# A change to a kernel

A Trainium2 kernel in raw Bass. Each change is traced through the code before it is run; then its result is given, and at the end why.

## The inputs

From the reference program:

~~~python
kernel_name = 'mk_conv_seq_d2_conv_nchw256_cc1be4'
~~~

The reference program's inputs, by name, type and shape:

~~~text
x: float32 [32, 256, 32, 32]
L0_conv_Wg: float32 [128, 256]
L0_conv_bg: float32 [128]
L0_conv_Wth: float32 [128, 256]
L0_conv_bth: float32 [128]
L0_conv_Wph: float32 [128, 256]
L0_conv_bph: float32 [128]
L0_conv_Ww: float32 [256, 128]
L0_conv_bw: float32 [256]
L0_conv_gamma: float32 [256]
L0_conv_beta: float32 [256]
L1_conv_weights: float32 [256, 256, 3, 3]
L1_conv_gamma: float32 [256]
L1_conv_beta: float32 [256]
~~~

## The kernel

This version passes the check below. Parts that the changes do not touch are left out, as marked.

~~~python
from contextlib import ExitStack
import concourse.bass as bass
from concourse import mybir
fp32 = mybir.dt.float32
fp16 = mybir.dt.float16
bf16 = mybir.dt.bfloat16
fp8 = mybir.dt.float8e4
u8 = mybir.dt.uint8
i16 = mybir.dt.int16
ALU = mybir.AluOpType
ACT = mybir.ActivationFunctionType
AX = mybir.AxisListType
P = 128
B, C, H, W = 32, 256, 32, 32
IC = C // 2
N = H * W
KT = C // P
HALF = 512
NH = N // HALF
NT = N // P
NQ = 4
QW = N // NQ
RH = H // NH
HP, WP = H + 2, W + 2
TAPS = 9
WJ = W // 2
PLANES = 4
PLANE_ORDER = (1, 2, 0, 3)
# ... lines 29 to 34 stand in the diff
W_S, TH_S, PH_S, G_S, Y_S, WW_S = 2.0**10, 2.0**6, 2.0**6, 2.0**6, 2.0**8, 2.0**9
TH_F = TH_S / W_S
G_F = G_S / W_S
SCORE_F = 1.0 / (TH_S * PH_S)
Y_F = Y_S / G_S
WY_F = 1.0 / (Y_S * WW_S)
def wait_count(eng, sem, value):
    if isinstance(value, int) and value <= 0:
        return
    eng.wait_ge(sem, value)
def wait_alone(eng, sem, value):
    wait_count(eng, sem, value)
    if not isinstance(value, int):
        eng.sem_inc(carrier[eng.engine], 1)
carrier = {}
def pairs(eng, first, last, emit, peel_front, peel_back, unroll=2):
    for b in range(first, first + peel_front):
        emit(b, b % unroll, b // unroll)
    lo, hi = first + peel_front, last + 1 - peel_back
    assert (hi - lo) % unroll == 0
    if hi > lo:
        with eng.Fori(0, (hi - lo) // unroll) as turn:
            for u in range(unroll):
                b = lo + u
                emit(turn * unroll + b, b % unroll, turn + b // unroll)
    for b in range(hi, last + 1):
        emit(b, b % unroll, b // unroll)
def build(nc, x, wgT, wthT, wphT, wwT, bg, bth, bph, bw, gamma0, beta0, w_cin, w_cout, gamma1, beta1, out):
    with ExitStack() as ctx:
        ctx.enter_context(nc.allow_non_contiguous_dma(reason="columns of parameters"))
        def sb(name, shape, dt, stack=ctx):
            return stack.enter_context(nc.sbuf_tensor(name, shape, dt))
        def sem(name):
            return ctx.enter_context(nc.semaphore(name))
        y_dram = nc.dram_tensor("y_scratch", [B, P, 2, N], fp16, kind="Internal").ap()
        z_dram = nc.dram_tensor("z_scratch", [B, KT, P, N], fp32, kind="Internal").ap()
# ... lines 71 to 73 left out
        wproj = sb("wproj", [P, 3, KT, 2, IC], fp16)
        ww16 = sb("ww16", [P, 2, C], fp16)
        wu = sb("wu", [P, KT, 3, PLANES, C], fp8)
        b_ic = sb("b_ic", [P, 3], fp32)
        b_ics = sb("b_ics", [P, 3], fp32)
        ch0 = sb("ch0", [P, 3, KT], fp32)
        ch1 = sb("ch1", [P, 2, KT], fp32)
# ... lines 81 to 87 stand in the diff
        a0 = sb("a0", [P, KT], fp32)
        c0 = sb("c0", [P, KT], fp32)
# ... lines 90 to 100 stand in the diff
        x32 = sb("x32", [P, 2, KT, N], fp32, pa)
        x16 = sb("x16", [P, 2, 2, KT, N], fp16, pa)
        t32 = sb("t32", [P, 2, HALF], fp32, pa)
        tp16 = sb("tp16", [P, 2, 2, 2, N], fp16, pa)
        g16 = sb("g16", [P, 2, 2, NT, IC], fp16, pa)
        negmax = sb("negmax", [P, 2], fp32, pa)
        shift = sb("shift", [P, 2], fp32, pa)
# ... lines 108 to 113 stand in the diff
        p16_lo = p16[:, :, 1].bitcast(bf16)
        pT_part = (pT[:, 0:NT], pT[:, NT:2 * NT].bitcast(bf16))
        def x_part(par, a, c, cols):
# ... lines 117 to 126 stand in the diff
        tout = zb.ap().rearrange("p a k n -> p (a k) n")
        psum = ctx.enter_context(nc.psum_tensor("psum", [P, 8, HALF], fp32))
        S = [psum[:, 0:2, :], psum[:, 2:4, :]]
        YB = [psum[:, 4, 0:QW], psum[:, 5, 0:QW]]
        M = [psum[:, 6, :], psum[:, 7, :]]
        w_loaded, b_loaded, wc_loaded = sem("w_loaded"), sem("b_loaded"), sem("wc_loaded")
        whi_ready, wlo_ready, bias_ready, conv_w_ready, alpha_ready = (
            sem("whi_ready"), sem("wlo_ready"), sem("bias_ready"), sem("conv_w_ready"), sem("alpha_ready"))
        x_loaded, xh_ready, xl_ready = [sem(f"x_loaded{i}") for i in range(2)], sem("xh_ready"), sem("xl_ready")
        x_first, warm_ready = sem("x_first"), sem("warm_ready")
        g_done, gh_ready, gl_ready = sem("g_done"), sem("gh_ready"), sem("gl_ready")
        tp_done, t32_ready, tph_ready, tpl_ready = sem("tp_done"), sem("t32_ready"), sem("tph_ready"), sem("tpl_ready")
        s_done, max_ready, shift_ready, exp_done = sem("s_done"), sem("max_ready"), sem("shift_ready"), sem("exp_done")
        recip_ready, phi_ready, plo_ready = (
            sem("recip_ready"), sem("p_hi_ready"), sem("p_lo_ready"))
# ... lines 142 to 148 stand in the diff
        xb_loaded = [sem(f"xb_loaded{i}") for i in range(2)]
        yb_loaded = [sem(f"yb_loaded{i}") for i in range(2)]
        z_stored = [sem(f"z_stored{i}") for i in range(2)]
        v_stored = [sem(f"v_stored{i}") for i in range(2)]
        z_kept, v_dve, v_pool = sem("z_kept"), sem("v_dve"), sem("v_pool")
        wyb_done, z_ready, sign_ready = sem("wyb_done"), sem("z_ready"), sem("sign_ready")
        conv_done = [sem(f"conv_done{o}") for o in range(KT)]
        conv_stats = [sem(f"conv_stats{o}") for o in range(KT)]
        m_copied = [sem(f"m_copied{o}") for o in range(KT)]
        uv_ready = [sem(f"uv_ready{o}") for o in range(KT)]
# ... lines 159 to 164 stand in the diff
            carrier[e.engine] = sem(f"waited_{e.engine.name}")
        block = ctx.enter_context(nc.Block())
        def phase_a(eng, emit):
            pairs(eng, -2, B, emit, peel_front=4, peel_back=5)
        def in_batch(b, low=0, high=B - 1):
            return not isinstance(b, int) or low <= b <= high
        Y_EVAC = {0: (-1, 1), 2: (-1, 2), 4: (-1, 3), 6: (0, 0)}
        Y_RUN = {0: (-1, 2), 2: (-1, 3), 4: (0, 0), 6: (0, 1)}
        X_SPLIT = {3: (0, 0), 5: (0, 1), 7: (0, 2), 0: (-1, 3)}
        X_SPLIT_LO = {4: (0, 0), 6: (0, 1), 0: (-1, 2), 1: (-1, 3)}
        def wcols(part, parts):
            return slice(part * TAPS * C // parts, (part + 1) * TAPS * C // parts)
        def transform(eng, plane, par):
            d = [img[:, par, :, 1:1 + H, k:k + W - 1:2] for k in range(4)]
            left, right, op = ((d[0], d[2], ALU.subtract), (d[1], d[2], ALU.add),
                               (d[2], d[1], ALU.subtract), (d[1], d[3], ALU.subtract))[plane]
# ... lines 181 to 193 stand in the diff
            eng.dma_start(x32[:, 0, 0], x_v[0, :, 0]).then_inc(x_first, 16)
            eng.dma_start(x32[:, 0, 1], x_v[0, :, 1]).then_inc(x_loaded[0], 16)
            for i, w in enumerate((wthT, wphT, wgT)):
                eng.dma_start(wst[:, i], w.rearrange("(k p) i -> p k i", p=P)).then_inc(w_loaded, 16)
            eng.dma_start(wwst[:, :], wwT).then_inc(w_loaded, 16)
            for i, v in enumerate((bth, bph, bg)):
                eng.dma_start(b_ic[:, i:i + 1], v.rearrange("(p a) -> p a", a=1)).then_inc(b_loaded, 16)
            for i, v in enumerate((bw, gamma0, beta0)):
                eng.dma_start(ch0[:, i], v.rearrange("(k p) -> p k", p=P)).then_inc(b_loaded, 16)
            for i, v in enumerate((gamma1, beta1)):
                eng.dma_start(ch1[:, i], v.rearrange("(k p) -> p k", p=P)).then_inc(b_loaded, 16)
# ... lines 205 to 207 left out
            def load_y(b, par):
                eng.dma_start(yb[:, par], y_dram[b]).then_inc(yb_loaded[par], 16)
            def turn(b, par, _):
                for t in range(NT):
                    bt, nt = (b, t - 1) if t else (b - 1, NT - 1)
                    if in_batch(bt):
                        wait_alone(eng, plo_ready, NT * bt + nt + 1)
                        wait_alone(eng, y_done, NQ * (bt - 1) + nt // 2 + 1)
                        eng.dma_start_transpose(
                            pT[:, :, nt * P:(nt + 1) * P],
                            p16[:, nt % RING].rearrange("p a n -> p (a n)")).then_inc(pT_ready[nt], 16)
# ... lines 219 to 224 stand in the diff
                    if isinstance(b, int) and (b, t) == (-1, 3):
                        eng.dma_start(wconv[:, :, :], w_cin.rearrange("(k p) n -> p k n", p=P)).then_inc(wc_loaded, 16)
                    if isinstance(b, int) and b == B - 4 and t >= 4:
                        k, cols = (t - 4) // 2, wcols((t - 4) % 2, 2)
                        eng.wait_ge(conv_w_ready, 4)
                        eng.dma_start(wconv[:, k, cols], w_cout[k * P:(k + 1) * P, cols]).then_inc(wcout_loaded, 16)
                    if isinstance(b, int) and b in (B - 3, B - 2) and t == 2:
# ... lines 232 to 237 left out
            def turn_b1(b, par, n):
# ... lines 239 to 249 left out
                if in_batch(b - 1, 0, B - 3):
                    wait_alone(eng, v_dve, 2 * b)
                    wait_alone(eng, v_pool, 2 * b)
                    eng.dma_start(v_dram[b - 1], v8[:, 1 - par].rearrange("p a k h w -> p (a k h w)").bitcast(u8)).then_inc(
# ... lines 254 to 259 left out
            def load_z(b, r, half):
                eng.dma_start(zin[:, r], z_dram[b, half]).then_inc(z_loaded[r], 16)
            def load_v(b, par):
                eng.dma_start(v8[:, par].rearrange("p a k h w -> p (a k h w)").bitcast(u8), v_dram[b]).then_inc(
                    v_loaded[par], 16)
            for half in range(KT):
                first = half * B
# ... lines 267 to 291 stand in the diff
                    k = NT * b + t
                    if t >= 4 and in_batch(b + 1):
                        j = t - 4
                        eng.wait_ge(tph_ready, 4 * (b + 1) + j + 1)
                        cols = slice((j % 2) * HALF, (j % 2 + 1) * HALF)
                        eng.tensor_tensor(tp16[:, 1 - par, j // 2, 1, cols], t32[:, j % 2],
                                          tp16[:, 1 - par, j // 2, 0, cols], ALU.subtract).then_inc(tpl_ready, 1)
                    if in_batch(b):
                        eng.wait_ge(max_ready, k + 1)
                        wait_alone(eng, exp_done, k - 1)
                        eng.tensor_scalar(shift[:, t % 2:t % 2 + 1], negmax[:, t % 2:t % 2 + 1],
                                          SCORE_F, None, ALU.mult).then_inc(shift_ready, 1)
                    if t in X_SPLIT_LO and in_batch(b + 2 + X_SPLIT_LO[t][0]):
                        db, c = X_SPLIT_LO[t]
                        xp, cols = (par + db) % 2, slice((c % 2) * HALF, (c % 2 + 1) * HALF)
                        if isinstance(b, int) and b + 2 + db == 0 and c % 2:
                            continue
                        eng.wait_ge(xh_ready, 4 * (b + 2 + db) + c + 1)
                        eng.tensor_tensor(x_part(xp, 1, c // 2, cols), x32[:, xp, c // 2, cols],
                                          x_part(xp, 0, c // 2, cols), ALU.subtract).then_inc(xl_ready, 1)
                    if t - 1 in Y_EVAC and in_batch(b + Y_EVAC[t - 1][0]):
                        db, q = Y_EVAC[t - 1]
                        yp, cols = (par + db) % 2, slice(q * QW, (q + 1) * QW)
                        eng.wait_ge(yh_ready, NQ * (b + db) + q + 1)
# ... lines 316 to 322 stand in the diff
            for row in (0, HP - 1):
                eng.memset(v8[:, :, :, :, row, :].rearrange("p r a k w -> p (r a k) w"), 0.0).then_inc(border_ready, 1)
            def sums(half, i):
                eng.wait_ge(m_copied[half], 2 * i + 2)
                wait_count(eng, s_ready[half], 2 * i)
                eng.tensor_tensor(mm[:, 2], mm[:, 0], mm[:, 1], ALU.add).then_inc(uv_ready[half], 1)
                eng.tensor_tensor(mm[:, 3], mm[:, 0], mm[:, 1], ALU.subtract).then_inc(
                    uv_ready[half], 1)
            def turn_b1(b, par, n):
                if in_batch(b - 1):
                    wait_count(eng, v_stored[1 - par], 16 * (n - 1 + par))
                    wait_count(eng, conv_done[0], PLANES * (b - 2))
# ... lines 335 to 342 left out
        def _(eng):
            eng.wait_ge(warm_ready, 1)
            eng.activation(warm[:, 1:2], warm[:, 0:1], ACT.Exp)
            def turn(b, par, n):
                for t in range(NT):
                    k = NT * b + t
                    bt, nt = (b, t - 1) if t else (b - 1, NT - 1)
                    if isinstance(b, int) and (b, t) == (-1, 1):
# ... lines 351 to 354 left out
                        eng.activation(ww16[:, 0], wwst[:, :], ACT.Copy, scale=WW_S).then_inc(whi_ready, 1)
                    if 1 <= t <= 2 and in_batch(b):
                        eng.wait_ge(g_done, 2 * b + t)
                        wait_count(eng, y_done, NQ * (b - 1))
                        eng.activation(g16[:, par, 0, 4 * t - 4:4 * t].rearrange("p a i -> p (a i)"), M[t - 1], ACT.Copy,
                                       scale=G_F).then_inc(gh_ready, 1)
                    if 3 <= t <= 6 and in_batch(b + 1):
                        j = t - 3
                        if isinstance(b, int) and b == -1 and j == 0:
                            eng.wait_ge(bias_ready, 1)
                        eng.wait_ge(tp_done, 4 * (b + 1) + j + 1)
                        wait_count(eng, tpl_ready, 4 * (b + 1) + j - 1)
                        eng.activation(t32[:, j % 2], M[j % 2], ACT.Identity, bias=b_ics[:, j // 2:j // 2 + 1],
                                       scale=TH_F).then_inc(t32_ready, 1)
# ... lines 369 to 377 stand in the diff
                        bo = bt if nt >= RING else bt - 1
                        wait_count(eng, pT_ready[(nt - RING) % NT], 16 * (bo + 1))
                        eng.activation(p16[:, nt % RING, 0], p32[:, nt % 2], ACT.Copy,
                                       scale=rden[:, nt % 2:nt % 2 + 1]).then_inc(phi_ready, 1)
                    if t in X_SPLIT and in_batch(b + 2 + X_SPLIT[t][0]):
                        db, c = X_SPLIT[t]
                        xp, cols = (par + db) % 2, slice((c % 2) * HALF, (c % 2 + 1) * HALF)
                        first_image = isinstance(b, int) and b + 2 + X_SPLIT[t][0] == 0
                        if first_image and c == 0:
                            eng.wait_ge(x_first, 16)
                        elif c == (2 if first_image else 0):
                            wait_count(eng, g_done, 2 * (b + 1))
                            eng.wait_ge(x_loaded[xp], 16 * (n + 2 + db))
                        eng.activation(x_part(xp, 0, c // 2, cols), x32[:, xp, c // 2, cols], ACT.Copy).then_inc(xh_ready, 1)
                    if in_batch(b):
                        eng.wait_ge(shift_ready, k + 1)
                        wait_count(eng, plo_ready, k - 1)
                        eng.activation(p32[:, t % 2], S[t % 2].rearrange("p a n -> p (a n)"), ACT.Exp,
                                       bias=shift[:, t % 2:t % 2 + 1], scale=SCORE_F,
                                       accum_out=den[:, t % 2:t % 2 + 1]).then_inc(exp_done, 1)
                    if isinstance(b, int) and b == 1 and t >= 4:
                        k, cols = (t - 4) // 2, wcols((t - 4) % 2, 2)
# ... lines 400 to 412 left out
            def turn_b1(b, par, n):
                if in_batch(b - 2):
                    copy_m(0, b - 2, [psum[:, 4 + a] for a in range(PLANES)])
                if in_batch(b):
                    for i in range(4):
                        o, h = i // 2, i % 2
                        if i == 0:
                            wait_count(eng, v_dve, 2 * (b - 1))
                            wait_count(eng, v_pool, 2 * (b - 1))
                        wait_alone(eng, z_ready, 4 * b + i + 1)
                        eng.activation(img[:, par, o, 1 + h * RH:1 + (h + 1) * RH, 1:1 + W],
                                       zb[:, par, o, h * HALF:(h + 1) * HALF].rearrange("p (r w) -> p r w", w=W),
                                       ACT.Sign, bias=c0[:, o:o + 1], saturate=False).then_inc(sign_ready, 1)
# ... lines 426 to 428 left out
            for half in range(KT):
                first = half * B
                eng.wait_ge(var_ready, 2 + half)
                eng.activation(fold[:, 1, half:half + 1, 1], fold[:, 1, half:half + 1, 0], ACT.Sqrt).then_inc(sqrt_ready, 1)
# ... lines 433 to 439 stand in the diff
                    if half == 0:
                        copy_m(1, i, [psum[:, 4 * (r % 2) + a] for a in range(PLANES)])
                output_turns(eng, half, turn_out)
        @block.vector
        def _(eng):
            steps = [0]
            def chain(ins):
                steps[0] += 1
                ins.then_inc(dve_step, 1)
                eng.wait_ge(dve_step, steps[0])
            for c in (1, 3):
                cols = slice((c % 2) * HALF, (c % 2 + 1) * HALF)
                eng.wait_ge(xh_ready, c + 1)
# ... lines 453 to 464 left out
            eng.tensor_scalar(b_ics[:, 2:3], b_ic[:, 2:3], Y_S, None, ALU.mult).then_inc(bias_ready, 1)
            def weight_step(i):
# ... lines 467 to 470 left out
                if step < 2:
                    chain(eng.tensor_copy(wu[:, k, :, 3 * step], g[2 * step]))
                elif step == 2:
                    chain(eng.tensor_tensor(wsum[:, 0], g[0], g[2], ALU.add))
                elif step < 5:
                    chain(eng.tensor_tensor(wsum[:, step - 2], wsum[:, 0], g[1], ALU.subtract if step == 4 else ALU.add))
# ... lines 477 to 486 stand in the diff
                    bt, nt = (b, t - 1) if t else (b - 1, NT - 1)
                    if in_batch(bt):
                        eng.wait_ge(exp_done, k)
                        eng.reciprocal(rden[:, nt % 2:nt % 2 + 1], den[:, nt % 2:nt % 2 + 1]).then_inc(recip_ready, 1)
                    if 2 <= t <= 3 and in_batch(b):
                        j = t - 2
                        eng.wait_ge(gh_ready, 2 * b + j + 1)
                        eng.scalar_tensor_tensor(g16[:, par, 1, 4 * j:4 * j + 4].rearrange("p a i -> p (a i)"), M[j], G_F,
                                                 g16[:, par, 0, 4 * j:4 * j + 4].rearrange("p a i -> p (a i)"),
                                                 op0=ALU.mult, op1=ALU.subtract).then_inc(gl_ready, 1)
                    if t >= 4 and in_batch(b + 1):
                        j = t - 4
                        eng.wait_ge(t32_ready, 4 * (b + 1) + j + 1)
                        if j == 0:
                            wait_count(eng, s_done, NT * b)
                        eng.tensor_copy(tp16[:, 1 - par, j // 2, 0, (j % 2) * HALF:(j % 2 + 1) * HALF],
                                        t32[:, j % 2]).then_inc(tph_ready, 1)
# ... lines 504 to 517 stand in the diff
                        eng.tensor_reduce(negmax[:, t % 2:t % 2 + 1], S[t % 2].rearrange("p a n -> p (a n)"),
                                          AX.X, ALU.max, negate=True).then_inc(max_ready, 1)
                    if in_batch(bt):
                        eng.wait_ge(phi_ready, k)
# ... lines 522 to 527 stand in the diff
                            weight_step(place)
                        elif place < WEIGHT_STEPS + KT * 4:
                            k, part = (place - WEIGHT_STEPS) // 4, (place - WEIGHT_STEPS) % 4
                            eng.wait_ge(wcout_loaded, 64)
# ... lines 532 to 566 stand in the diff
                for e in range(2):
                    eng.wait_ge(uv_ready[half], 2 * i + e + 1)
                    wait_alone(eng, conv_done[half], PLANES * i + 3 + e)
                    eng.tensor_tensor(pairs_of[:, :, :, e], mm[:, 2 + e].rearrange("p (r j) -> p r j", j=WJ),
                                      banks[PLANE_ORDER[2 + e]].rearrange("p (r j) -> p r j", j=WJ),
                                      ALU.subtract if e else ALU.add).then_inc(s_ready[half], 1)
                eng.wait_ge(s_ready[half], 2 * i + 2)
                for h in range(NH):
                    eng.bn_stats(stats1[:, half, NH * b + h], s_all[:, b, h * HALF:(h + 1) * HALF]).then_inc(
                        conv_stats[half], 1)
            def turn_b1(b, par, n):
                if in_batch(b - 1):
                    wait_count(eng, v_stored[1 - par], 16 * (n - 1 + par))
                    wait_count(eng, conv_done[0], PLANES * (b - 2))
# ... lines 581 to 585 left out
                if in_batch(b):
                    for i in range(4):
# ... lines 588 to 595 left out
                        cols = slice(h * HALF, (h + 1) * HALF)
                        eng.scalar_tensor_tensor(zb[:, par, o, cols], psum[:, i], a0[:, o:o + 1], xb[:, par, o, cols],
                                                 op0=ALU.mult, op1=ALU.add).then_inc(z_ready, 1)
                if in_batch(b - 2):
                    results(0, b - 2, b - 2, [psum[:, 4 + a] for a in range(PLANES)])
            b1_turns(eng, turn_b1, B + 1)
# ... lines 602 to 623 stand in the diff
                    eng.tensor_tensor(tout[:, r], tout[:, r], z, ALU.add).then_inc(out_ready, 1)
                    if half == 0:
                        results(1, i, b, [psum[:, 4 * (r % 2) + a] for a in range(PLANES)])
                output_turns(eng, half, turn_out)
        @block.tensor
        def _(eng):
            def three(dst, stat, mov, first, last):
                eng.matmul(dst, stat(0), mov(0), start=first, stop=False)
                eng.matmul(dst, stat(0), mov(1), start=False, stop=False)
                return eng.matmul(dst, stat(1), mov(0), start=False, stop=last)
            def y_part(b, par, q, second):
                n = NQ * b + q
                if not second:
                    eng.wait_ge(pT_ready[2 * q], 16 * (b + 1))
                    eng.wait_ge(pT_ready[2 * q + 1], 16 * (b + 1))
                    eng.wait_ge(gl_ready, 2 * (b + 1))
                    wait_count(eng, y32_ready, n - 1)
                cols = slice(q * QW, (q + 1) * QW)
                for m in range(4 * second, 4 * second + 4):
                    last = three(YB[q % 2], lambda a: g16[:, par, a, m], lambda a: pT_part[a][:, m, cols],
# ... lines 644 to 649 stand in the diff
                    o, h = i // 2, i % 2
                    wait_count(eng, z_ready, 4 * (b - 1) + i + 1)
                    three(psum[:, i], lambda a: ww16[:, a, o * P:(o + 1) * P],
                          lambda a: yb[:, par, a, h * HALF:(h + 1) * HALF], True, True).then_inc(wyb_done, 1)
            def turn(b, par, _):
                for t in range(NT):
                    k = NT * b + t
                    if isinstance(b, int) and (b, t) == (B, 2):
                        eng.wait_ge(exp_done, NT * B)
                        wy_again(0, 0, 0)
                    if in_batch(b):
# ... lines 661 to 663 left out
                        rows = slice(t * P, (t + 1) * P)
                        for stat, mov in ((0, 0), (0, 1), (1, 0)):
                            for h in range(NH):
                                last = eng.matmul(S[t % 2][:, h], tp16[:, par, 0, stat, rows],
                                                  tp16[:, par, 1, mov, h * HALF:(h + 1) * HALF],
                                                  start=(stat == 0 and mov == 0), stop=(stat == 1))
                        last.then_inc(s_done, 1)
                    db, q = Y_RUN[t - t % 2]
# ... lines 672 to 681 stand in the diff
                                last = three(M[t][:, m * IC:(m + 1) * IC], lambda a: x_part(par, a, c, rows),
                                             lambda a: wproj[:, 2, c, a], c == 0, c == KT - 1)
                        last.then_inc(g_done, 1)
                    if 2 <= t <= 5 and in_batch(b + 1):
                        j = t - 2
                        if j == 0:
                            eng.wait_ge(xl_ready, 4 * (b + 2))
                            if isinstance(b, int) and b == -1:
                                eng.wait_ge(wlo_ready, 2)
                        if j < 2:
                            wait_count(eng, gl_ready, 2 * b + j + 1)
                        else:
                            eng.wait_ge(t32_ready, 4 * (b + 1) + j - 1)
                        cols = slice((j % 2) * HALF, (j % 2 + 1) * HALF)
                        for c in range(KT):
# ... lines 697 to 716 stand in the diff
                        made, who = (DVE_PLANES, v_dve) if a in DVE_PLANES else (POOL_PLANES, v_pool)
                        wait_alone(eng, who, 2 * b + made.index(a) + 1)
                    wait_alone(eng, m_copied[half] if i < 2 else s_ready[half], 2 * before + i % 2 + 1)
                    for c in range(KT):
                        for dy in range(3):
                            last = eng.matmul(banks[a], wu[:, c, dy, a, half * P:(half + 1) * P],
# ... lines 723 to 729 stand in the diff
                if in_batch(b, 1):
                    wy_again(b, par, n)
                if in_batch(b - 2):
                    conv(0, v8[:, par], b - 2, [psum[:, 4 + a] for a in range(PLANES)], b - 3)
# ... lines 734 to 763 left out
~~~

## The check

Each version is built for the chip and then run in the instruction-level simulator with its race detector on. The run must end, and the outputs must be finite and agree with the reference within bounds. A version can fail by a data race, a semaphore race, a deadlock, NaN or inf, wrong values, a read of memory that it has not written, or a refusal by the build. The simulator fills memory that was never written with NaN and refuses most reads of bytes that still belong to an earlier tile.

## Change 1, to the kernel above

~~~diff
--- before.py
+++ after.py
@@ -29,6 +29,7 @@
 DVE_PLANES, POOL_PLANES = (1, 0), (2, 3)
 VSIZE = PLANES * KT * HP * WJ
 KEPT = B // 2
+LATE_B, LATE_C = 3, 2
 WEIGHT_STEPS = 14
 RING = 4
 EPS = 1e-5
@@ -81,7 +82,10 @@
         alpha = sb("alpha", [P, KT], fp32)
         warm = sb("warm", [P, 2], fp32)
         wabs = sb("wabs", [P, KT, 4], fp32)
-        stats0 = sb("stats0", [P, KT, B * NH, 6], fp32)
+        alpha2 = sb("alpha2", [P, KT], fp32)
+        alpha_g = sb("alpha_g", [P, KT], fp32)
+        stats_y = sb("stats_y", [P, B * NQ, 6], fp32)
+        mean_y = sb("mean_y", [P, 2], fp32)
         stats1 = sb("stats1", [P, KT, B * NH, 6], fp32)
         aggr = sb("aggr", [P, 2, KT, 2], fp32)
         fold = sb("fold", [P, 2, KT, 10], fp32)
@@ -90,11 +94,20 @@
         a1 = sb("a1", [P, KT], fp32)
         c1 = sb("c1", [P, KT], fp32)
         xb = sb("xb", [P, 2, KT, N], fp32)
-        yb = sb("yb", [P, 2, 2, N], fp16)
-        img = sb("img", [P, 2, KT, HP, WP], fp8)
+        b1 = ExitStack()
+        yb = sb("yb", [P, 2, 2, N], fp16, b1)
+        img = sb("img", [P, 2, KT, HP, WP], fp8, b1)
+        b1.close()
+        late_b = sb("late_b", [P, 4 * N * 2 + 2 * KT * HP * WP], u8)
+        late_b32 = late_b[:, 0:LATE_B * N * 4].bitcast(fp32).rearrange("p (a n) -> p a n", n=N)
         pa = ExitStack()
         wst = sb("wst", [P, 3, KT, IC], fp32, pa)
         wwst = sb("wwst", [P, C], fp32, pa)
+        gram = sb("gram", [P, 2, IC], fp32, pa)
+        ones = sb("ones", [P, 1], fp32, pa)
+        xmean = sb("xmean", [P, KT], fp32, pa)
+        xmean16 = sb("xmean16", [P, KT], fp16, pa)
+        y_shift = sb("y_shift", [P, 2], fp32, pa)
         wconv = sb("wconv", [P, KT, TAPS * C], fp32, pa)
         wsign = sb("wsign", [P, KT, TAPS, C], fp8, pa)
         wsum = sb("wsum", [P, 3, 3, C], bf16, pa)
@@ -108,6 +121,8 @@
         den = sb("den", [P, 2], fp32, pa)
         rden = sb("rden", [P, 2], fp32, pa)
         p32 = sb("p32", [P, 2, N], fp32, pa)
+        w_t = p32[:, 0, 0:C]
+        second = p32[:, 1, 0:IC]
         p16 = sb("p16", [P, RING, 2, N], fp16, pa)
         pT = sb("pT", [P, 2 * NT, N], fp16, pa)
         x16_lo = x16[:, :, 1].bitcast(bf16)
@@ -117,10 +132,15 @@
             return x16_lo[:, par, c, cols] if a else x16[:, par, 0, c, cols]
         y32 = sb("y32", [P, 2, QW], fp32, pa)
         y16 = sb("y16", [P, 2, 2, N], fp16, pa)
+        yT = sb("yT", [P, 2 * NT, IC], fp16, pa)
         pa.close()
         s_all = sb("s_all", [P, B, N], i16)
         zb = sb("zb", [P, 2, KT, N], fp32)
-        v8 = sb("v8", [P, 2, PLANES, KT, HP, WJ], fp8)
+        b2 = ExitStack()
+        v8 = sb("v8", [P, 2, PLANES, KT, HP, WJ], fp8, b2)
+        b2.close()
+        late_c = sb("late_c", [P, 2 * VSIZE], u8)
+        late_c32 = late_c[:, 0:LATE_C * N * 4].bitcast(fp32).rearrange("p (a n) -> p a n", n=N)
         mm = sb("mm", [P, 4, HALF], fp32)
         zc = sb("zc", [P, KEPT, N], fp32)
         zin = xb.ap().rearrange("p a k n -> p (a k) n")
@@ -142,7 +162,10 @@
         pT_ready = [sem(f"pT_ready{t}") for t in range(NT)]
         y_done, y32_ready, yh_ready, yl_ready, y_stored = (
             sem("y_done"), sem("y32_ready"), sem("yh_ready"), sem("yl_ready"), sem("y_stored"))
-        wy_done, wy_stats = sem("wy_done"), sem("wy_stats")
+        xmean_ready, shift_done, y_bias_ready = sem("xmean_ready"), sem("shift_done"), sem("y_bias_ready")
+        yT_ready, gram_done, gram_added = sem("yT_ready"), sem("gram_done"), sem("gram_added")
+        mean_ready, second_ready, product_done, w_t_ready, moments_done = (
+            sem("mean_ready"), sem("second_ready"), sem("product_done"), sem("w_t_ready"), sem("moments_done"))
         dve_step, sqrt_ready, var_ready = sem("dve_step"), sem("sqrt_ready"), sem("var_ready")
         norm0_ready, norm1_ready = sem("norm0_ready"), sem("norm1_ready")
         border_ready, wu_ready, wcout_loaded = sem("border_ready"), sem("wu_ready"), sem("wcout_loaded")
@@ -159,6 +182,7 @@
         s_ready = [sem(f"s_ready{o}") for o in range(KT)]
         v_loaded = [sem(f"v_loaded{i}") for i in range(2)]
         z_loaded = [sem(f"z_loaded{i}") for i in range(4)]
+        late_b_loaded, late_c_loaded = sem("late_b_loaded"), sem("late_c_loaded")
         tout_ready, out_ready = sem("tout_ready"), sem("out_ready")
         out_stored = [sem(f"out_stored{i}") for i in range(4)]
         for e in (nc.sync, nc.scalar, nc.gpsimd, nc.tensor, nc.vector):
@@ -181,13 +205,14 @@
             return eng.tensor_tensor(v8[:, par, plane, :, 1:1 + H, :], left, right, op, saturate=False)
         def b1_turns(eng, emit, last):
             pairs(eng, 0, last, emit, peel_front=4, peel_back=last + 1 - B)
+        RINGED = B - KEPT - LATE_B - LATE_C
         def output_turns(eng, half, emit):
             if half == 0:
-                pairs(eng, 0, B - 1, lambda i, r, n: emit(i, B - 1 - i, r, n, False), peel_front=4, peel_back=4, unroll=4)
+                pairs(eng, 0, B - 1, lambda i, r, n: emit(i, B - 1 - i, r, n), peel_front=4, peel_back=4, unroll=4)
             else:
-                pairs(eng, 0, KEPT - 1, lambda i, r, n: emit(i, 2 * i + 1, r, n, False),
-                      peel_front=4, peel_back=4, unroll=4)
-                pairs(eng, KEPT, B - 1, lambda i, r, n: emit(i, 2 * (i - KEPT), r, n, True),
+                pairs(eng, 0, KEPT - 1, lambda i, r, n: emit(i, 2 * i + 1, r, n),
+                      peel_front=KEPT, peel_back=0, unroll=4)
+                pairs(eng, KEPT, B - 1, lambda i, r, n: emit(i, 2 * (i - KEPT), r, n),
                       peel_front=0, peel_back=0, unroll=4)
         @block.sync
         def _(eng):
@@ -219,6 +244,11 @@
                     if t == 6 and in_batch(b - 1):
                         wait_alone(eng, yl_ready, NQ * b)
                         eng.dma_start(y_dram[b - 1], y16[:, 1 - par]).then_inc(y_stored, 16)
+                    if t == 7 and in_batch(b - 1):
+                        wait_alone(eng, yl_ready, NQ * b)
+                        wait_alone(eng, gram_done, b - 1)
+                        eng.dma_start_transpose(
+                            yT[:, :, :], y16[:, 1 - par].rearrange("p a n -> p (a n)")).then_inc(yT_ready, 16)
                     if t == 2 and in_batch(b + 3, 2):
                         wait_alone(eng, xl_ready, 4 * (b + 2))
                         eng.dma_start(x32[:, 1 - par], x_v[b + 3]).then_inc(x_loaded[1 - par], 16)
@@ -267,25 +297,36 @@
                 for r in range(4):
                     wait_count(eng, out_ready, first - 3 + r)
                     load_z(2 * r + 1 if half else B - 1 - r, r, half)
+                if half == 0:
+                    eng.wait_ge(v_dve, 2 * B)
+                    eng.wait_ge(v_pool, 2 * B)
+                    for i in range(LATE_B):
+                        eng.dma_start(late_b32[:, i], z_dram[2 * (RINGED + i) + 1, 1]).then_inc(late_b_loaded, 16)
+                else:
+                    eng.wait_ge(conv_done[1], PLANES * B)
+                    for i in range(LATE_C):
+                        eng.dma_start(late_c32[:, i], z_dram[2 * (RINGED + LATE_B + i) + 1, 1]).then_inc(
+                            late_c_loaded, 16)
                 def next_v(i, b, r):
                     if half == 0 and in_batch(i + 2):
                         wait_alone(eng, conv_done[1], PLANES * (i + 1))
                         load_v(b - 2, 1 - r % 2)
-                def turn_out(i, b, r, _, keep):
-                    if isinstance(i, int) and i < 2:
-                        next_v(i, b, r)
+                def turn_out(i, b, r, _):
+                    next_v(i, b, r)
                     wait_alone(eng, out_ready, first + i + 1)
                     eng.dma_start(out_v[b, half], tout[:, r]).then_inc(out_stored[r], 16)
-                    if not keep and in_batch(i + 4, high=KEPT - 1 if half else B - 1):
-                        load_z(b + 8 if half else b - 4, r, half)
-                    if not isinstance(i, int) or i >= 2:
-                        next_v(i, b, r)
+                    if half == 0 and in_batch(i + 4):
+                        load_z(b - 4, r, half)
+                    if half == 1 and in_batch(i + 4, high=RINGED - 1) and isinstance(i, int):
+                        load_z(b + 8, r, half)
                 output_turns(eng, half, turn_out)
             for r in range(4):
                 eng.wait_ge(out_stored[r], 16 * KT * B // 4)
         @block.gpsimd
         def _(eng):
             eng.memset(warm[:, 0:1], 0.0).then_inc(warm_ready, 1)
+            eng.memset(ones[:, :], 1.0)
+            eng.memset(gram[:, :, :], 0.0).then_inc(gram_added, 1)
             eng.memset(img[:, :, :, :, :], 0.0).then_inc(border_ready, 1)
             def turn(b, par, _):
                 for t in range(NT):
@@ -316,7 +357,7 @@
                         eng.tensor_tensor(y16[:, yp, 1, cols], y32[:, q % 2], y16[:, yp, 0, cols],
                                           ALU.subtract).then_inc(yl_ready, 1)
             phase_a(eng, turn)
-            eng.wait_ge(wy_stats, 4 * B)
+            eng.wait_ge(gram_added, B + 1)
             eng.wait_ge(y_stored, 16 * B)
             eng.wait_ge(alpha_ready, KT * 4)
             eng.wait_ge(wu_ready, 4)
@@ -369,9 +410,11 @@
                     if t in Y_EVAC and in_batch(b + Y_EVAC[t][0]):
                         db, q = Y_EVAC[t]
                         count = NQ * (b + db) + q
+                        if isinstance(b, int) and b == 0:
+                            eng.wait_ge(y_bias_ready, 1)
                         eng.wait_ge(y_done, count + 1)
                         wait_count(eng, yl_ready, count - 1)
-                        eng.activation(y32[:, q % 2], YB[q % 2], ACT.Identity, bias=b_ics[:, 2:3],
+                        eng.activation(y32[:, q % 2], YB[q % 2], ACT.Identity, bias=y_shift[:, 1:2],
                                        scale=Y_F).then_inc(y32_ready, 1)
                     if in_batch(bt):
                         eng.wait_ge(recip_ready, k)
@@ -433,7 +476,7 @@
                 eng.wait_ge(norm1_ready, half + 1)
                 for i in range(2):
                     eng.wait_ge(z_stored[i], 16 * (B // 2))
-                def turn_out(i, b, r, n, _):
+                def turn_out(i, b, r, n):
                     wait_alone(eng, out_stored[r], 16 * (first // 4 + n))
                     eng.activation(tout[:, r], s_all[:, b], ACT.Identity, bias=c1[:, half:half + 1],
                                    scale=a1[:, half:half + 1]).then_inc(tout_ready, 1)
@@ -477,10 +520,10 @@
                 else:
                     a = step - 4
                     eng.tensor_scalar(wu[:, k, :, a], wsum[:, a], 0.5, None, ALU.mult, saturate=False).then_inc(wu_ready, 1)
-            def count_wy(b, h):
-                for o in range(KT):
-                    eng.wait_ge(wy_done, 4 * b + 2 * h + o + 1)
-                    eng.bn_stats(stats0[:, o, NH * b + h], M[o]).then_inc(wy_stats, 1)
+            def add_gram(b):
+                wait_count(eng, gram_done, b + 1)
+                eng.tensor_tensor(gram[:, :, :].rearrange("p a i -> p (a i)"), gram[:, :, :].rearrange("p a i -> p (a i)"),
+                                  M[0][:, 0:2 * IC], ALU.add).then_inc(gram_added, 1)
             def turn(b, par, _):
                 for t in range(NT):
                     k = NT * b + t
@@ -504,14 +547,13 @@
                     if t - 1 in Y_EVAC and in_batch(b + Y_EVAC[t - 1][0]):
                         db, q = Y_EVAC[t - 1]
                         eng.wait_ge(y32_ready, NQ * (b + db) + q + 1)
+                        eng.bn_stats(stats_y[:, NQ * (b + db) + q], y32[:, q % 2])
                         if q == 0:
-                            wait_count(eng, wy_done, 4 * (b - 1))
+                            wait_count(eng, yT_ready, 16 * (b - 1))
                             wait_count(eng, y_stored, 16 * (b - 1))
                         eng.tensor_copy(y16[:, (par + db) % 2, 0, q * QW:(q + 1) * QW], y32[:, q % 2]).then_inc(yh_ready, 1)
-                    if t == 7 and in_batch(b - 1):
-                        count_wy(b - 1, 0)
-                    if t == 0 and in_batch(b - 2):
-                        count_wy(b - 2, 1)
+                    if t == (1 if isinstance(b, int) and b == B else 7) and in_batch(b - 2):
+                        add_gram(b - 2)
                     if in_batch(b):
                         eng.wait_ge(s_done, k + 1)
                         wait_count(eng, shift_ready, k - 1)
@@ -522,6 +564,16 @@
                         eng.scalar_tensor_tensor(p16_lo[:, nt % RING], p32[:, nt % 2], rden[:, nt % 2:nt % 2 + 1],
                                                  p16[:, nt % RING, 0], op0=ALU.mult,
                                                  op1=ALU.subtract).then_inc(plo_ready, 1)
+                    if isinstance(b, int) and (b, t) == (-1, 4):
+                        eng.wait_ge(xh_ready, 4)
+                        chain(eng.tensor_reduce(xmean[:, :], x16[:, 0, 0], AX.X, ALU.add))
+                        eng.tensor_scalar(xmean16[:, :], xmean[:, :], 1.0 / N, None, ALU.mult).then_inc(xmean_ready, 1)
+                    if isinstance(b, int) and (b, t) == (-1, 7):
+                        eng.wait_ge(shift_done, 1)
+                        chain(eng.scalar_tensor_tensor(y_shift[:, 0:1], M[0][:, 0:1], Y_S / W_S, b_ics[:, 2:3],
+                                                       op0=ALU.mult, op1=ALU.add))
+                        eng.tensor_tensor(y_shift[:, 1:2], b_ics[:, 2:3], y_shift[:, 0:1],
+                                          ALU.subtract).then_inc(y_bias_ready, 1)
                     if isinstance(b, int) and b >= B - 4:
                         place = NT * (b - (B - 4)) + t
                         if place < WEIGHT_STEPS:
@@ -532,35 +584,42 @@
                             eng.tensor_reduce(wabs[:, k, part:part + 1], wconv[:, k, wcols(part, 4)], AX.X, ALU.add,
                                               apply_absolute_value=True).then_inc(alpha_ready, 1)
             phase_a(eng, turn)
-            count_wy(B - 1, 1)
-            def rsqrt_steps(layer, cols, scale2):
-                f = lambda i: fold[:, layer, cols, i]
-                if layer == 0:
-                    chain(eng.tensor_scalar(f(0), aggr[:, 0, cols, 1], scale2, EPS, ALU.mult, ALU.add))
-                else:
-                    chain(eng.tensor_tensor(f(6), alpha[:, cols], alpha[:, cols], ALU.mult))
-                    chain(eng.tensor_tensor(f(7), aggr[:, 1, cols, 1], f(6), ALU.mult))
-                    chain(eng.tensor_scalar(f(0), f(7), EPS, None, ALU.add))
+            eng.wait_ge(yh_ready, NQ * B)
+            eng.bn_aggr(mean_y[:, :], stats_y[:, :, :].rearrange("p a s -> p (a s)")).then_inc(mean_ready, 1)
+            add_gram(B - 1)
+            var_count = [0]
+            def root(between):
                 eng.sem_inc(var_ready, 1)
                 var_count[0] += 1
+                between()
                 eng.wait_ge(sqrt_ready, var_count[0])
+            def half_rstd(f):
                 chain(eng.reciprocal(f(2), f(1)))
                 chain(eng.tensor_tensor(f(3), f(0), f(2), ALU.mult))
                 chain(eng.tensor_tensor(f(4), f(1), f(3), ALU.add))
                 chain(eng.reciprocal(f(3), f(4)))
-                chain(eng.tensor_scalar(f(5), f(3), 2.0, None, ALU.mult))
-            var_count = [0]
-            both = slice(0, KT)
-            eng.wait_ge(wy_stats, 4 * B)
-            for o in range(KT):
-                chain(eng.bn_aggr(aggr[:, 0, o], stats0[:, o].rearrange("p a s -> p (a s)")))
-            rsqrt_steps(0, both, WY_F * WY_F)
             f = lambda i: fold[:, 0, :, i]
-            chain(eng.tensor_tensor(f(6), f(5), ch0[:, 1], ALU.mult))
-            chain(eng.tensor_scalar(a0[:, :], f(6), WY_F, None, ALU.mult))
-            chain(eng.scalar_tensor_tensor(f(7), aggr[:, 0, :, 0], WY_F, ch0[:, 0], op0=ALU.mult, op1=ALU.add))
-            chain(eng.tensor_tensor(f(8), ch0[:, 0], f(7), ALU.subtract))
-            chain(eng.tensor_tensor(f(9), f(8), f(6), ALU.mult))
+            chain(eng.tensor_scalar(f(6), ch0[:, 1], 2.0, None, ALU.mult))
+            eng.wait_ge(gram_added, B + 1)
+            eng.scalar_tensor_tensor(second, gram[:, 1], 2.0, gram[:, 0], op0=ALU.mult,
+                                     op1=ALU.add).then_inc(second_ready, 1)
+            eng.wait_ge(product_done, 1)
+            eng.tensor_tensor(w_t, M[1][:, 0:C], wwst[:, :], ALU.mult).then_inc(w_t_ready, 1)
+            eng.wait_ge(moments_done, 1)
+            chain(eng.tensor_scalar(f(7), M[0][:, 0:KT], 1.0 / Y_S, None, ALU.mult))
+            chain(eng.tensor_tensor(f(8), f(7), f(7), ALU.mult))
+            eng.wait_ge(moments_done, 2)
+            chain(eng.scalar_tensor_tensor(f(9), YB[0][:, 0:KT], 1.0 / (B * N * Y_S * Y_S), f(8), op0=ALU.mult,
+                                           op1=ALU.subtract))
+            chain(eng.tensor_scalar(f(0), f(9), 0.0, EPS, ALU.max, ALU.add))
+            def mean_steps():
+                chain(eng.tensor_tensor(f(8), f(7), ch0[:, 0], ALU.add))
+                chain(eng.tensor_tensor(f(8), ch0[:, 0], f(8), ALU.subtract))
+            root(mean_steps)
+            half_rstd(f)
+            chain(eng.tensor_tensor(f(5), f(3), f(6), ALU.mult))
+            chain(eng.tensor_scalar(a0[:, :], f(5), WY_F, None, ALU.mult))
+            chain(eng.tensor_tensor(f(9), f(8), f(5), ALU.mult))
             eng.tensor_tensor(c0[:, :], f(9), ch0[:, 2], ALU.add).then_inc(norm0_ready, 1)
             def results(half, i, b, banks):
                 pairs_of = s_all[:, b].rearrange("p (r j e) -> p r j e", j=WJ, e=2)
@@ -602,22 +661,32 @@
             eng.wait_ge(alpha_ready, KT * 4)
             chain(eng.tensor_reduce(alpha[:, :], wabs[:, :, :], AX.X, ALU.add))
             chain(eng.tensor_scalar(alpha[:, :], alpha[:, :], 1.0 / (C * TAPS), None, ALU.mult))
+            chain(eng.tensor_tensor(alpha2[:, :], alpha[:, :], alpha[:, :], ALU.mult))
+            chain(eng.tensor_tensor(alpha_g[:, :], alpha[:, :], ch1[:, 0], ALU.mult))
+            chain(eng.tensor_scalar(alpha_g[:, :], alpha_g[:, :], 2.0, None, ALU.mult))
             for half in range(KT):
                 first = half * B
                 one = slice(half, half + 1)
+                f = lambda i: fold[:, 1, one, i]
                 eng.wait_ge(conv_stats[half], NH * B)
                 chain(eng.bn_aggr(aggr[:, 1, half], stats1[:, half].rearrange("p a s -> p (a s)")))
-                rsqrt_steps(1, one, None)
-                f = lambda i: fold[:, 1, one, i]
-                chain(eng.tensor_tensor(f(6), f(5), ch1[:, 0, one], ALU.mult))
-                chain(eng.tensor_tensor(a1[:, one], f(6), alpha[:, one], ALU.mult))
+                chain(eng.tensor_scalar(f(0), aggr[:, 1, one, 1], alpha2[:, one], EPS, ALU.mult, ALU.add))
+                root(lambda: None)
+                half_rstd(f)
+                chain(eng.tensor_tensor(a1[:, one], f(3), alpha_g[:, one], ALU.mult))
                 chain(eng.tensor_tensor(f(7), aggr[:, 1, one, 0], a1[:, one], ALU.mult))
                 chain(eng.tensor_tensor(f(8), ch1[:, 1, one], f(7), ALU.subtract))
                 eng.tensor_tensor(c1[:, one], f(8), c0[:, one], ALU.add).then_inc(norm1_ready, 1)
-                def turn_out(i, b, r, n, keep):
+                def turn_out(i, b, r, n):
                     eng.wait_ge(tout_ready, first + i + 1)
-                    if keep:
+                    if half == 1 and not isinstance(i, int):
                         z = zc[:, i - KEPT]
+                    elif half == 1 and i >= RINGED + LATE_B:
+                        z = late_c32[:, i - RINGED - LATE_B]
+                        eng.wait_ge(late_c_loaded, 16 * LATE_C)
+                    elif half == 1 and i >= RINGED:
+                        z = late_b32[:, i - RINGED]
+                        eng.wait_ge(late_b_loaded, 16 * LATE_B)
                     else:
                         z = zin[:, r]
                         eng.wait_ge(z_loaded[r], 16 * (first // 4 + n + 1))
@@ -644,6 +713,19 @@
                                  m == 0, m == NT - 1)
                 if second:
                     last.then_inc(y_done, 1)
+            def y_gram(b, turn_of):
+                eng.wait_ge(yT_ready, 16 * (b + 1))
+                if isinstance(turn_of, int) and turn_of > B:
+                    eng.wait_ge(gram_added, b + 1)
+                elif isinstance(turn_of, int) and turn_of >= B - 1:
+                    eng.wait_ge(gl_ready, 2 * min(turn_of, B - 1) + 1)
+                    eng.wait_ge(gram_added, b + 1)
+                else:
+                    eng.wait_ge(t32_ready, 4 * (turn_of + 1) + 3)
+                for m in range(NT):
+                    last = eng.matmul(M[0][:, 0:2 * IC].rearrange("p (a i) -> p a i", a=2), yT[:, m], yT[:, m::NT],
+                                      start=(m == 0), stop=(m == NT - 1))
+                last.then_inc(gram_done, 1)
             def wy_again(b, par, n):
                 eng.wait_ge(yb_loaded[par], 16 * (n + 1))
                 for i in range(4):
@@ -672,10 +754,12 @@
                     if in_batch(b + db):
                         y_part(b + db, (par + db) % 2, q, t % 2)
                     if t < 2 and in_batch(b):
-                        if isinstance(b, int) and b <= 1:
-                            eng.wait_ge(t32_ready, 4 * (b + 1))
-                        else:
-                            eng.wait_ge(wy_stats, 4 * (b - 1))
+                        eng.wait_ge(t32_ready, 4 * (b + 1))
+                        if t == 0:
+                            if isinstance(b, int) and b == 0:
+                                eng.wait_ge(y_bias_ready, 1)
+                            else:
+                                eng.wait_ge(gram_added, b - 1)
                         for m in range(4):
                             rows = slice((4 * t + m) * P, (4 * t + m + 1) * P)
                             for c in range(KT):
@@ -697,20 +781,28 @@
                             last = three(M[j % 2], lambda a: wproj[:, j // 2, c, a],
                                          lambda a: x_part(1 - par, a, c, cols), c == 0, c == KT - 1)
                         last.then_inc(tp_done, 1)
-                    if t >= 6 and in_batch(b - 1):
-                        h = t - 6
-                        eng.wait_ge(yl_ready, NQ * (b - 1) + 2 * (h + 1))
-                        for o in range(KT):
-                            if h == 1 or (isinstance(b, int) and b == B):
-                                wait_count(eng, wy_stats, 4 * (b - 1) + 2 * (h - 1) + o + 1)
-                            elif isinstance(b, int) and b == B - 1:
-                                eng.wait_ge(gl_ready, 2 * b + o + 1)
-                            else:
-                                eng.wait_ge(t32_ready, 4 * (b + 1) + 3 + o)
-                            last = three(M[o], lambda a: ww16[:, a, o * P:(o + 1) * P],
-                                         lambda a: y16[:, 1 - par, a, h * HALF:(h + 1) * HALF], True, True)
-                            last.then_inc(wy_done, 1)
+                    if isinstance(b, int) and (b, t) == (-1, 7):
+                        eng.wait_ge(xmean_ready, 1)
+                        eng.wait_ge(t32_ready, 4)
+                        for c in range(KT):
+                            last = eng.matmul(M[0][:, 0:1], wproj[:, 2, c, 0], xmean16[:, c:c + 1],
+                                              start=(c == 0), stop=(c == KT - 1))
+                        last.then_inc(shift_done, 1)
+                    if t == (0 if isinstance(b, int) and b == B else 6) and in_batch(b - 2):
+                        y_gram(b - 2, b)
             phase_a(eng, turn)
+            y_gram(B - 1, B + 1)
+            eng.wait_ge(gram_added, B + 1)
+            eng.wait_ge(mean_ready, 1)
+            for o in range(KT):
+                last = eng.matmul(M[0][:, o:o + 1], wwst[:, o * P:(o + 1) * P], mean_y[:, 0:1], start=True, stop=True)
+            last.then_inc(moments_done, 1)
+            eng.wait_ge(second_ready, 1)
+            eng.matmul(M[1][:, 0:C], second, wwst[:, :], start=True, stop=True).then_inc(product_done, 1)
+            eng.wait_ge(w_t_ready, 1)
+            for o in range(KT):
+                last = eng.matmul(YB[0][:, o:o + 1], p32[:, 0, o * P:(o + 1) * P], ones[:, :], start=True, stop=True)
+            last.then_inc(moments_done, 1)
             def conv(half, v, b, banks, before):
                 for i, a in enumerate(PLANE_ORDER):
                     if half == 0:
@@ -723,7 +815,6 @@
                                               v[:, a, c, dy:dy + H].rearrange("p h w -> p (h w)"),
                                               start=(c == 0 and dy == 0), stop=(c == KT - 1 and dy == 2))
                     last.then_inc(conv_done[half], 1)
-            eng.wait_ge(wy_stats, 4 * B)
             eng.wait_ge(y32_ready, NQ * B)
             eng.wait_ge(wu_ready, 4)
             def turn_b1(b, par, n):
~~~

### Trace

1. Hunks in order.
 - `LATE_B, LATE_C = 3, 2`.
 - `stats0` becomes `stats_y`; new `alpha2`, `alpha_g`, `mean_y`.
 - `yb`, `img` go into stack `b1`, closed, then `late_b`; `pa` gains `gram`, `ones`, `xmean`, `xmean16`, `y_shift`, `yT`; `w_t`, `second` are views of `p32`.
 - `v8` goes into `b2`, closed, then `late_c`.
 - Semaphores: `wy_*` out; gram, shift, moment and late ones in.
 - `output_turns` drops `keep`, peels 16 in half 1.
 - SP: a `yT` transpose, late loads, `next_v` moved first.
 - Pool: two memsets, new end wait.
 - ACT: bias `y_shift`, new signature.
 - DVE: `add_gram`, `bn_stats` on `y32`, shift steps, new moment algebra, factored layer 1, three sources of `z`.
 - PE: `y_gram`, shift matmul, moment matmuls, changed waits.

2. Space, in bytes. Persistent: 10240 (weights) + 64 + 64 + 3072 + 8 + 3072 + 32 + 160 + 32 + 16384 (`xb`) + 12816 (`late_b`) = 45944. `pa`: up to `y_shift` 5144, `wconv` 23576, `wsum` 32792, `x32` 49176, `x16` 65560, `t32` 69656, `tp16` 86040, `g16` 94232, the four small columns 94264, `p32` 102456, `p16` 118840, `pT` 151608, `y32` 153656, `y16` 161848, `yT` 165944. After `pa.close()` the second layout is 164352. The larger total is 211888. The Trainium skill on SBUF gives about 208 KiB usable. Rounding each tensor to 32 bytes gives 212384, which fits with about 450 to spare. Coarser rounding could exceed it; nothing printed shows that.

3. Aliases. `yb` 8192 + `img` 4624 = 12816, and `late_b` is that size; three images take 12288. `v8` is 2·4352 = 8704; two images take 8192. SP fills `late_b` after `v_dve` and `v_pool` reach 2B: every transform has read `img`, and sign, z and wy (hence `yb`) precede it. `late_c` is filled after `conv_done[1]` reaches 4B, the last read of `v8`. Both close. The `z_stored` wait on SP lies in left-out lines; half 0's own loads need it too.

4. M[0] (bank 6), middle turn b=10. t=0 writes g(10) after `t32_ready` 44 and `gram_added` 9. The memset gives 1 and adds 0..7 give 8, so add(7), made in DVE turn 9, is covered. t=2 waits `gl_ready` 21, t=4 waits `t32_ready` 45, and t=6 runs `y_gram(8)` after `t32_ready` 47, so j=2 is out of M[0]. DVE adds at t=7 after `gram_done` 9. The bank is never shared by two engines at once.

5. First trips. b=0 waits `y_bias_ready`; b=1 waits for 0; b=2 waits `gram_added` 1, which only the Pool memset can supply, because DVE's first add needs `gram_done`. That orders the memset before add(0) through PE. Is the in-place `gram` read-after-write on DVE open, given the skill's warning about same-engine reads? PE waits for the previous add before the next `gram_done`, so it is ordered through PE.

6. Last trips. b=31: `y_gram(29)` waits `gl_ready` 63 and `gram_added` 30. b=32, t=0: `y_gram(30)` waits `gram_added` 31, DVE adding at t=1. After the phase: `y_gram(31)` waits 32, and DVE adds after `gram_done` 32. The total is 33 = B+1, which every end wait names.

7. `yT` has one buffer. SP at turn b, t=7 waits `yl_ready` 4b and `gram_done` b-1, so gram(b-2) is finished and the previous transpose has landed: one DMA in flight on `yT_ready`. `y16` is rewritten at q=0 after `yT_ready` 16(b-1), covering b-2. All transposes come from SP, one stream, so the skill's transpose warning does not bite. Could SP at (b,7) cycle with PE at (b,6)? PE needs `pT_ready[2]` and `[3]` from SP t=3 and 4, and `yT(b-2)` from SP turn b-1; no cycle. At turn 32, PE t=0 needs SP (31,7), which needs gram(29) at PE (31,6); also acyclic.

8. Shift. DVE (-1,4) waits `xh_ready` 4, whose fourth chunk ACT issues at (-1,0). PE (-1,7) waits `xmean_ready` and `t32_ready` 4, leaving M[0] free. Its read of `wproj[:, 2]` follows ACT's t=1 steps if those write it; those lines are left out. DVE reads M[0], then signals `y_bias_ready`; PE's next M[0] write and ACT's first evacuation at (0,6) wait for that. `b_ics` reaches DVE ordered through `bias_ready`, ACT and `t32_ready`. Image 2 overwrites `x16` after `g_done` 2, itself behind `y_bias_ready`.

9. `bn_stats(stats_y…)` carries no increment. The following copy raises `yh_ready`, and DVE waits 4B before `bn_aggr`; the skill calls the VectorE queue strict FIFO. `y32` is refilled only after `yl_ready`, which follows that copy. `ones` is memset before `gram`: the later memset's completion needs every Pool core, and each core takes its instructions in order.

10. Algebra. `yT[:, m]` against `yT[:, m::NT]` gives hi·hi and hi·lo. `second` = hh + 2·hl, valid in a quadratic form. `second`.T @ W times W, summed by `ones`, over B·N·Y_S² gives the second moment; `f(7)` is the mean without the constant bias. `f(3)` is half the reciprocal root, `f(6)` is 2γ, so `a0` is right; `f(8)` = -`f(7)` gives `c0`. The same shifted `y16` goes to `y_dram`, so the shift cancels in the normalisation. Layer 1: `f(3)`·2αγ equals the old product, and `alpha2` gives the same variance.

11. End matmuls. M[0], M[1] and bank 4 are free once `gram_added` is 33, since that add follows the last `yl_ready` and so the last evacuation. `wy_again(0,0,0)` uses banks 0 to 3. `second` and `w_t` overwrite `p32` after its last softmax readers. Pool's `v8` borders overlap `tp16` and `g16`; `gram_added` 33 follows PE's last reads of both. Each DVE instruction has at most one PSUM input. Two columns with `start=True` in one bank do not accumulate, so clearing the bits is harmless.

12. Output turns. RINGED = 11. Half 1: i=0..10 use `zin`; loads are 4 initial plus i=0..6, so i=10 waits `z_loaded[2]` 16·(8+2+1), the third load of that slot in half 1. i=11..13 read images 23, 25, 27; i=14 and 15 read 29 and 31; the rest is `zc` in the loop. Waits 48 and 32 match the DMA counts. Does `next_v` before `out_ready` deadlock? conv(1,i) needs `v8` loaded at SP turn i-2 and earlier evacuations, whose z loads are at least four turns old. No cycle. `conv_done[1]` 128 needs only half 0's work. The printed SP, ACT and DVE callbacks match the new argument count.

13. Weighing: no fault is established. The riskiest new access is `add_gram`'s in-place update against `y_gram`'s next write of M[0]; `eng.wait_ge(gram_added, b - 1)` at t=0 and the `gram_added` waits at the tail close it. Residual risk is the narrow SBUF margin and numerics near the sign. The forecast is a pass.

Verdict before the run: it passes the check (chance of passing: 83 in 100).

### Result

The version passed the check.

## Why change 1 passed

A near version read memory that it had not written, or went out of bounds:

~~~text
RuntimeError: Attempt to read data for sbuf tensor mean_y (id: 19) accessed memory that's uninitialized
~~~

From that version to this one:

~~~diff
--- before.py
+++ after.py
@@ -165,6 +165,6 @@
         xmean_ready, shift_done, y_bias_ready = sem("xmean_ready"), sem("shift_done"), sem("y_bias_ready")
         yT_ready, gram_done, gram_added = sem("yT_ready"), sem("gram_done"), sem("gram_added")
-        second_ready, product_done, w_t_ready, moments_done = (
-            sem("second_ready"), sem("product_done"), sem("w_t_ready"), sem("moments_done"))
+        mean_ready, second_ready, product_done, w_t_ready, moments_done = (
+            sem("mean_ready"), sem("second_ready"), sem("product_done"), sem("w_t_ready"), sem("moments_done"))
         dve_step, sqrt_ready, var_ready = sem("dve_step"), sem("sqrt_ready"), sem("var_ready")
         norm0_ready, norm1_ready = sem("norm0_ready"), sem("norm1_ready")
@@ -585,4 +585,6 @@
                                               apply_absolute_value=True).then_inc(alpha_ready, 1)
             phase_a(eng, turn)
+            eng.wait_ge(yh_ready, NQ * B)
+            eng.bn_aggr(mean_y[:, :], stats_y[:, :, :].rearrange("p a s -> p (a s)")).then_inc(mean_ready, 1)
             add_gram(B - 1)
             var_count = [0]
@@ -599,5 +601,4 @@
             f = lambda i: fold[:, 0, :, i]
             chain(eng.tensor_scalar(f(6), ch0[:, 1], 2.0, None, ALU.mult))
-            chain(eng.bn_aggr(mean_y[:, :], stats_y[:, :, :].rearrange("p a s -> p (a s)")))
             eng.wait_ge(gram_added, B + 1)
             eng.scalar_tensor_tensor(second, gram[:, 1], 2.0, gram[:, 0], op0=ALU.mult,
@@ -793,4 +794,5 @@
             y_gram(B - 1, B + 1)
             eng.wait_ge(gram_added, B + 1)
+            eng.wait_ge(mean_ready, 1)
             for o in range(KT):
                 last = eng.matmul(M[0][:, o:o + 1], wwst[:, o * P:(o + 1) * P], mean_y[:, 0:1], start=True, stop=True)
~~~

The place that could most easily have broken is the mean handed from VectorE to TensorE. After `phase_a`, VectorE issues `eng.bn_aggr(mean_y[:, :], ...)` with `.then_inc(mean_ready, 1)`. TensorE runs `eng.wait_ge(mean_ready, 1)` before the matmul whose moving operand is `mean_y[:, 0:1]`. The increment sits on the producing instruction, so it marks that write complete.

The near version lacked the semaphore. Its `bn_aggr` stood after `add_gram(B - 1)`, and TensorE waited only for `eng.wait_ge(gram_added, B + 1)`. That count is 33: the memset plus 32 adds. The last add reaches it before VectorE gets to the old `bn_aggr`, so 33 said nothing about `mean_y`. The message names `mean_y` as uninitialized but no instruction; in the printed lines its only reader is that matmul. The `mean_ready` increment and wait close the gap.

The deciding rule, from the Trainium skill's overview: engines run in parallel and synchronize only through semaphores, so a wait must count the instruction that writes the bytes read, or one known to complete after it. Four other new handovers (`second_ready`, `product_done`, `w_t_ready`, `moments_done`) each have their own increment and wait. No chip run is shown.

The trace in hindsight. The forecast was right. No step that the verdict rests on proved false; step 1 miscounts, since the new DVE `turn_out` takes `z` from four places (`zc`, `late_c32`, `late_b32`, `zin`), not three. Steps 4 to 6 decided it: their `gram_added` counts (9 at turn 10, 33 at the end) recount correctly, as do the 211888 bytes of step 2. The trace has a gap, though: step 9 follows `bn_aggr` only to its inputs, and step 11 checks the end matmuls for banks, yet no step quotes `mean_ready` or asks when TensorE may read `mean_y`. Step 13 named `add_gram` as the riskiest access instead. Step 3 (`z_stored` on SP) and step 8 (writers of `wproj`) rested on left-out lines. The result settles for the simulator the doubts about the SBUF margin and the numerics near the sign.

To carry over. When a statistic computed on one engine becomes a matmul operand on another, check that the wait before the matmul counts the instruction that writes that tensor, or one known to complete after it, and not an earlier step of the same engine.
